# A change to a kernel

A Trainium2 kernel in raw Bass. Each change is traced through the code before it is run; then its result is given, and at the end why.

## The inputs

From the reference program:

~~~python
kernel_name = 'mk_decoder_postln_d1_seqx_r2_d645f7'
~~~

The reference program's inputs, by name, type and shape:

~~~text
x: float32 [32, 100, 512]
ctx_1024: float32 [32, 722, 512]
L0_attn_Wq: float32 [512, 512]
L0_attn_Wk: float32 [512, 512]
L0_attn_Wv: float32 [512, 512]
L0_attn_Wo: float32 [512, 512]
L0_attn_bo: float32 [512]
L0_attn_w: float32 [16]
L0_attn_v: float32 [16]
L0_xattn_Wq: float32 [512, 512]
L0_xattn_bq: float32 [512]
L0_xattn_Wk: float32 [512, 512]
L0_xattn_bk: float32 [512]
L0_xattn_Wv: float32 [512, 512]
L0_xattn_bv: float32 [512]
L0_xattn_Wo: float32 [512, 512]
L0_xattn_bo: float32 [512]
L0_ffn_w_gate: int32 [1536, 512]
L0_ffn_w_up: int32 [1536, 512]
L0_ffn_w_down: int32 [512, 1536]
~~~

## The kernel

This version passes the check below. Parts that the changes do not touch are left out, as marked.

~~~python
from contextlib import ExitStack
import math
# ... lines 3 to 8 stand in the diff
KD = D // P
KF = F // P
N = B * T
GT = 640
NG = N // GT
TT = GT // P
HALF = GT // 2
# ... lines 16 to 31 left out
def wait(eng, sem, value):
    if isinstance(value, int) and value <= 0:
        return
    eng.wait_ge(sem, value)
# ... lines 36 to 38 left out
def later(g):
    return not isinstance(g, int) or g > 0
def col(base, width):
    return slice(base, base + width) if isinstance(base, int) else bass.ds(base, width)
# ... lines 43 to 50 left out
class Split:
    def __init__(self, sb, name, shape):
        self.parts = [sb(name + "_high", shape, F32R), sb(name + "_low", shape, F32R)]
    def __getitem__(self, part):
        return self.parts[part]
def split_weights(raws, targets, staging, sem_loaded, sem_high, sem_low, present=0):
# ... lines 57 to 59 left out
    def load(sp, which=every):
# ... lines 61 to 64 left out
    def high(act, which=every, chunks=range(KD)):
        for n in which:
            for k in chunks:
                wait(act, sem_loaded[n % 2], loaded(n))
                act.activation(targets[n][0][:, k, :], staging[n % 2][:, k, :], ACT.Copy).then_inc(sem_high, 1)
    def low(dve, which=every, chunks=range(KD)):
        for n in which:
            for k in chunks:
                wait(dve, sem_high, KD * n + k + 1)
                wait(dve, sem_loaded[n % 2], loaded(n))
                dve.tensor_tensor(targets[n][1][:, k, :], staging[n % 2][:, k, :],
                                  targets[n][0][:, k, :].bitcast(F32), ALU.subtract).then_inc(sem_low, 1)
    return load, high, low
def phase_self_attention(nc, sem, passed, xT, wq, wk, wv, w, v, v_d, rows_d, o_d, x, bo, bq, x1_d, cq_d, raws, cross_w,
                         w_gate, w_up, w_down, biggest, ctxT):
    next_w = raws[0:2]
    HALVES = 2 * KD
    UNITS = 2 * HALVES + TT
# ... lines 83 to 86 left out
    RING = 3
# ... lines 88 to 97 left out
    with ExitStack() as ctx, ExitStack() as of_attention, ExitStack() as of_units, ExitStack() as of_outputs:
        def sb(name, shape, dt=F32):
            return of_attention.enter_context(nc.sbuf_tensor("A_" + name, shape, dt))
        def right(held, name, shape, dt=F32):
            return held.enter_context(nc.sbuf_tensor(name, shape, dt, side="right"))
        def unit_sb(name, shape, dt=F32):
            return right(of_units, "A_" + name, shape, dt)
        def out_sb(name, shape, dt=F32):
            return right(of_outputs, "C_" + name, shape, dt)
# ... lines 107 to 112 left out
        W = [Split(unit_sb, n, [P, KD, D]) for n in ("wq", "wk", "wv")]
        wv_raw = unit_sb("wv_raw", [P, KD, D])
        xraw = unit_sb("xraw", [P, KD, GT])
        xs = [Split(unit_sb, f"x{i}", [P, KD, GT]) for i in range(2)]
# ... lines 117 to 131 left out
        late_turned = nc.alloc_sbuf_tensor_at("A_late_turned", [P, BLOCKS, H, 32], F32, offset=nc.sbuf_base)
# ... lines 133 to 156 left out
        def block_of(r):
            h = 0 if r < HALVES else 1
            r -= 0 if h == 0 else HALVES + 2
# ... lines 160 to 162 left out
        def slot(s, i):
            first, last = units_before(s), units_before(s + 1)
            return range(min(first + i, last), min(first + i + 1, last) if i < 3 else last)
# ... lines 166 to 175 left out
        def beyond(n):
            first = n * HALF // T * T
            return first + T - n * HALF if n % RING == 0 and 0 < first < n * HALF else 0
        def last_unit(b):
            g, r = divmod(b * T + T - 1, GT)
            return UNITS * g + (HALVES - 1 if r < HALF else 2 * HALVES + 1)
# ... lines 182 to 188 left out
        oraw, os = out_sb("oraw", [P, KD, GT]), Split(out_sb, "o", [P, KD, GT])
        xb = out_sb("xb", [P, TT, D])
        stats = [out_sb(f"stats{i}", [P, 6]) for i in range(2)]
        mv = [out_sb(f"mv{i}", [P, 2]) for i in range(2)]
        var_eps = [out_sb(f"var_eps{i}", [P, 1]) for i in range(2)]
        rstd = [out_sb(f"rstd{i}", [P, 1]) for i in range(2)]
# ... lines 195 to 197 left out
        late_wq = Split(lambda n, shape, dt: right(of_outputs, n, shape, dt), "cross_wq", [P, KD, D])
        r = [out_sb(f"r{i}", [P, D]) for i in range(2)]
        early_wo = Split(lambda n, shape, dt: right(of_outputs, n, shape, dt), "self_wo", [P, KD, D])
        norm_w = [early_wo, late_wq]
        of_attention.close()
        x1s = Split(out_sb, "x1s", [P, KD, GT])
# ... lines 204 to 211 stand in the diff
        ps_q = [ps_s[:, 2, :], ps_s[:, 3, :], ps_t[:, :], ps_o[:, :]]
        b_loaded = sem("C_b_loaded")
        w_loaded_c = [sem("C_w_loaded0"), sem("C_w_loaded1")]
# ... lines 215 to 225 left out
        biggest_done = sem("C_biggest_done")
        assert KD <= NG - 1
        with nc.Block() as block:
            c_load, c_high, c_low = split_weights([r.rearrange("(k p) n -> p k n", p=P) for r in raws], norm_w + cross,
                                                  [t[:, :, :] for t in staging], w_loaded_c, w_high_c, w_low_c, present=2)
            @block.sync
            def _(sp):
                x_cols = xT.rearrange("(k p) t -> p k t", p=P)
                o_tiled = o_d.rearrange("(m p) t -> p m t", p=P)
                def load_x(g):
# ... lines 236 to 238 left out
                    sp.dma_start(xraw[:, :, :], x_cols[:, :, col(g * GT, GT)]).then_inc(x_loaded, 16)
                def store_unit(u):
                    g, r = divmod(u, UNITS)
                    if r in V_UNIT:
                        n = TT * g + V_UNIT.index(r)
                        sp.wait_ge(unit_out, u + 1)
                        sp.dma_start(v_d[col(n * P, P), :], v_out[n % V_RING]).then_inc(v_stored[n % V_RING], 16)
                def load_v(b):
# ... lines 247 to 249 left out
                    sp.dma_start(vs[b % 3][:, :], v_d[col(b * T, T), :]).then_inc(v_loaded[b % 3], 16)
# ... lines 251 to 261 left out
                def store_o(b):
                    sp.wait_ge(o_done, b + 1)
                    sp.dma_start(o_tiled[:, :, col(b * T, T)], oo[b % 2][:, :, :]).then_inc(o_stored[b % 2], 16)
                def load_o(g, halves=(0, 1)):
                    for h in halves:
                        tiles = FIRST_TILES[h]
                        sp.wait_ge(o_low, TT * (g - 1) + tiles.stop)
                        first, end = tiles.start * P, tiles.stop * P
                        sp.dma_start(oraw[:, :, first:end],
                                     o_d.rearrange("(k p) t -> p k t", p=P)[:, :, g * GT + first:g * GT + end])\
                          .then_inc(o_loaded[h], 16)
                def load_x1(g, halves=(0, 1)):
                    for h in halves:
                        tiles = FIRST_TILES[h]
                        sp.wait_ge(r_done, TT * (g - 1) + tiles.stop)
                        first, end = tiles.start * P, tiles.stop * P
                        sp.dma_start(xb[:, tiles.start:tiles.stop, :],
                                     x[g * GT + first:g * GT + end, :].rearrange("(i p) n -> p i n", p=P))\
                          .then_inc(xb_loaded[h], 16)
                def store(g):
                    sp.wait_ge(x1_done, TT * (g + 1))
                    sp.dma_start(x1_d[col(g * GT, GT), :].rearrange("(i p) n -> p i n", p=P), x1[:, :, :])\
                      .then_inc(x1_stored, 16)
                def store_q(g):
                    for m in range(KD):
                        sp.wait_ge(qf_done, QU * g + 2 * (m + 1))
                        sp.dma_start(cq_d.rearrange("(m p) t -> p m t", p=P)[:, m, col(g * GT, GT)],
                                     qo[:, m, :]).then_inc(q_stored, 16)
                def load_ints(g):
                    for j, w in enumerate((w_gate, w_up, w_down)):
                        wait(sp, biggest_done, 3 * (g - 1) + j + 1)
                        if j < 2:
                            src, dst = w[col(g * P, P), :], ints[j][:, :]
                        else:
                            src = w[col(g * (KF // KD * P), KF // KD * P), :].rearrange("(a p) n -> p a n", p=P)
                            dst = ints[j][:, :].rearrange("p (a n) -> p a n", n=D)
                        sp.dma_start(dst, src).then_inc(int_loaded[j], 16)
                for h in range(2):
# ... lines 300 to 302 left out
                    sp.dma_start(xraw[:, :, h * HALF:(h + 1) * HALF], x_cols[:, :, col(h * HALF, HALF)])\
# ... lines 304 to 316 left out
                for a in range(4):
                    sheared = bass.AP(tensor=rows_d.tensor, offset=a * T * 2 * T + T - 1,
# ... lines 319 to 321 left out
                for m in range(4):
                    sp.dma_start(staging[0][HD * m:HD * (m + 1), :, :],
                                 next_w[0][col(m * P, P), :].rearrange("(j d) n -> d j n", j=4)).then_inc(next_loaded, 16)
# ... lines 325 to 374 left out
                for g in range(NG - 1):
# ... lines 376 to 383 left out
                    if g == 2:
                        sp.wait_ge(w_low_c, 4 * KD)
                        for k in range(KD):
                            sp.dma_start(ctx0_raw[k], ctxT.rearrange("b (k p) t -> b p k t", p=P)[0, :, k, :])\
# ... lines 388 to 391 left out
            def _(pool):
# ... lines 393 to 398 left out
                def split_x(g, k):
# ... lines 400 to 404 left out
                    pool.tensor_tensor(xs[g % 2][1][:, k, :], xraw[:, k, :], xs[g % 2][0][:, k, :].bitcast(F32),
                                       ALU.subtract).then_inc(x_low, 1)
# ... lines 407 to 423 left out
                def low_o(g, i):
# ... lines 425 to 427 left out
                    pool.tensor_tensor(os[1][:, :, cols], oraw[:, :, cols], os[0][:, :, cols].bitcast(F32),
                                      ALU.subtract).then_inc(o_low, 1)
# ... lines 430 to 438 left out
                pool.tensor_tensor(xs[0][1][:, :, second], xraw[:, :, second], xs[0][0][:, :, second].bitcast(F32),
                                   ALU.subtract).then_inc(x_low, 1)
# ... lines 441 to 464 left out
                for g in range(NG):
                    for i in range(TT):
# ... lines 467 to 469 left out
                        pool.tensor_tensor(rstd[n % 2][:, :], var_eps[n % 2][:, :], minus_half[:, :], ALU.pow)\
# ... lines 471 to 473 left out
                        elif g < 2:
# ... lines 475 to 477 left out
                        add_bias(g + 1, 1)
                    if 1 <= g < NG - 1:
                        for i in range(TT):
# ... lines 481 to 489 stand in the diff
            def _(act):
                def high_w(n, k):
                    if n == 0:
                        act.wait_ge(wq_loaded[k], 16)
                        tile = slice(k * P, (k + 1) * P)
                        act.activation(W[0][0][:, :, tile], staging[0][:, :, tile], ACT.Copy).then_inc(w_high, 1)
# ... lines 496 to 498 left out
                    act.activation(W[n][0][:, k, :], raw[:, k, :], ACT.Copy).then_inc(w_high, 1)
# ... lines 500 to 504 left out
                def take_unit(u):
                    g, r = divmod(u, UNITS)
                    act.wait_ge(unit_done, u + 1)
                    if r in V_UNIT:
                        n = TT * g + V_UNIT.index(r)
                        wait(act, v_stored[n % V_RING], 16 * (n // V_RING))
                        act.activation(v_out[n % V_RING], ps_u[u % 3][:, 0:D], ACT.Copy).then_inc(unit_out, 1)
# ... lines 512 to 515 left out
                    first = half % RING * HALF
                    if beyond(half):
                        act.activation(qk[which][:, m, RING * HALF:RING * HALF + beyond(half)],
                                       ps_u[u % 3][:, 0:beyond(half)], ACT.Copy)
                    act.activation(qk[which][:, m, first:first + HALF], ps_u[u % 3][:, 0:HALF], ACT.Copy).then_inc(unit_out, 1)
# ... lines 521 to 528 left out
                def take_result(b):
                    act.wait_ge(pv_done, b + 1)
                    wait(act, o_stored[b % 2], 16 * (b // 2))
                    act.activation(oo[b % 2][:, :, :], ps_o[:, :].rearrange("p (m t) -> p m t", m=QUADS)[:, :, 0:T],
                                   ACT.Copy).then_inc(o_done, 1)
                def high_o(g, i):
# ... lines 535 to 537 left out
                    act.activation(os[0][:, :, cols], oraw[:, :, cols], ACT.Copy).then_inc(o_high, 1)
                def high_x1(g, i):
# ... lines 540 to 545 left out
                    act.activation(turned_x1(g)[0][:, :, i * P:(i + 1) * P],
                                   ps_tx[n % 2].rearrange("p (k c) -> p k c", k=KD), ACT.Copy).then_inc(th_done, 1)
                act.wait_ge(first_loaded[0], 16)
                for k in range(KD):
                    act.activation(xs[0][0][:, k, 0:HALF], xraw[:, k, 0:HALF], ACT.Copy).then_inc(first_high, 1)
# ... lines 551 to 559 left out
                for s in range(B + 3):
# ... lines 561 to 573 left out
                    if s in WO_STEP:
                        act.wait_ge(next_loaded, 64)
                        c_high(act, [0], [WO_STEP.index(s)])
# ... lines 577 to 582 left out
                    if s == B + 1:
                        act.wait_ge(xwq_loaded, 16)
                        c_high(act, [1])
# ... lines 586 to 588 left out
                for g in range(NG):
# ... lines 590 to 594 left out
                    if g == 0:
                        act.wait_ge(b_freed, 1)
                        act.wait_ge(pv_done, B)
# ... lines 598 to 604 stand in the diff
                def low_w(n):
                    for k in range(KD):
                        dve.wait_ge(w_high, KD * n + k + 1)
                        if n == 0:
                            dve.wait_ge(wq_loaded[k], 16)
                            tile = slice(k * P, (k + 1) * P)
                            dve.tensor_tensor(W[0][1][:, :, tile], staging[0][:, :, tile],
                                              W[0][0][:, :, tile].bitcast(F32), ALU.subtract).then_inc(w_low, 1)
# ... lines 613 to 615 left out
                        dve.tensor_tensor(W[n][1][:, k, :], raw[:, k, :], W[n][0][:, k, :].bitcast(F32),
                                          ALU.subtract).then_inc(w_low, 1)
# ... lines 618 to 659 left out
                def low_o(g, i):
# ... lines 661 to 663 left out
                    dve.tensor_tensor(os[1][:, :, cols], oraw[:, :, cols], os[0][:, :, cols].bitcast(F32),
                                      ALU.subtract).then_inc(o_low, 1)
                def normalise(n):
# ... lines 667 to 671 left out
                    dve.tensor_scalar(x1[:, n % TT, :], r[n % 2][:, :], mv[n % 2][:, 0:1], rstd[n % 2][:, 0:1],
                                      ALU.subtract, ALU.mult).then_inc(x1_done, 1)
                def norm_tile(g, i):
# ... lines 675 to 681 left out
                    dve.bn_stats(stats[s][:, :], r[s][:, :]).then_inc(stat_done, 1)
                    wait_apart(dve, stat_done, n + 1, passed)
                    dve.bn_aggr(mv[s][:, :], stats[s][:, :]).then_inc(mv_done, 1)
                    dve.wait_ge(mv_done, n + 1)
                    dve.tensor_scalar(var_eps[s][:, :], mv[s][:, 1:2], EPS, None, ALU.add).then_inc(eps_done, 1)
# ... lines 687 to 690 left out
                def low_x1(g, i):
                    n = TT * g + i
                    dve.wait_ge(th_done, n + 1)
                    dve.tensor_tensor(turned_x1(g)[1][:, :, i * P:(i + 1) * P],
                                      ps_tx[n % 2].rearrange("p (k c) -> p k c", k=KD),
                                      turned_x1(g)[0][:, :, i * P:(i + 1) * P].bitcast(F32), ALU.subtract)\
                       .then_inc(tl_done, 1)
                def look_at_ints(g, j):
                    dve.wait_ge(int_loaded[j], 16 * g + 16)
                    if g == 0:
                        dve.tensor_reduce(biggest[:, j:j + 1], ints[j][:, :], AX.X, ALU.max,
                                          apply_absolute_value=True).then_inc(biggest_done, 1)
# ... lines 703 to 706 left out
                    dve.wait_ge(biggest_done, 3 * (g - 1) + j + 1)
                    dve.tensor_tensor(biggest[:, j:j + 1], biggest[:, j:j + 1], piece_max[:, j:j + 1], ALU.max)\
                       .then_inc(biggest_done, 1)
# ... lines 710 to 722 left out
                for k in range(KD):
                    dve.wait_ge(first_high, k + 1)
                    dve.tensor_tensor(xs[0][1][:, k, 0:HALF], xraw[:, k, 0:HALF], xs[0][0][:, k, 0:HALF].bitcast(F32),
                                      ALU.subtract).then_inc(first_low, 1)
# ... lines 727 to 733 left out
                for s in range(1, B + 2):
# ... lines 735 to 748 left out
                    if s - 1 in WO_STEP:
                        dve.wait_ge(next_loaded, 64)
                        c_low(dve, [0], [WO_STEP.index(s - 1)])
# ... lines 752 to 765 left out
                c_low(dve, [1], range(2))
                norm_tile(0, 3)
                low_o(1, 2)
                c_low(dve, [1], range(2, KD))
# ... lines 770 to 780 left out
            def _(pe):
# ... lines 782 to 803 left out
                def scores(b):
                    pe.wait_ge(unit_out, last_unit(b) + 1)
                    wait(pe, rel_done, b)
                    first = in_ring(b * T)
                    for m in range(QUADS):
                        for j in range(4):
                            r = slice(HD * j, HD * (j + 1))
                            last = pe.matmul(ps_s[0:T, j, m * T:(m + 1) * T], qk[0][r, m, first:first + T], qk[1][r, m, first:first + T],
# ... lines 812 to 849 left out
                def between(s, i):
# ... lines 851 to 854 left out
                    elif i < 3:
# ... lines 856 to 884 left out
    return cross, ident, minus_half, *largest, ctx0, q_stored
def phase_cross_and_feed_forward(nc, sem, passed, ctxT, cq_d, held, bk, bv, o_d, x1_d, wo, bo, w_gate, w_up, w_down, biggest, out):
    ST = -(-S // P)
    LAST = S - (ST - 1) * P
# ... lines 889 to 895 stand in the diff
    QB = T // BLOCKS
    RUN = ST * 32
    FOURS = (B - 2) // 4
    FOURTH_V_STEP = (5, 7, 8, 9, 11)
    TAIL_STEP = (-2, 1, 2, 3, 6, 6, 9, 9)
    FULL = S - LAST
    THIRD = 32
# ... lines 903 to 912 left out
    TURNED_FREE = {5: QUADS * B - 2, 16: QUADS * B - 1}
    FC = F // KD
    CONVERT_AT = {0: (2,), 1: (3,), 2: (4,), 9: (5,), 11: (6,), 13: (7,), 15: (8,), 17: (9,), 19: (10,), 21: (11,)}
# ... lines 916 to 922 stand in the diff
                self.at, self.end = start, end
            def __call__(self, name, shape, dt=F32):
                held = nc.alloc_sbuf_tensor_at(name, shape, dt, offset=self.at)
                self.at += -(-4 * math.prod(shape[1:]) // 32) * 32
                assert self.at <= self.end
                return held
        rest_size = 104512
        rest_at = (nc.sbuf_usable_end - rest_size) // 32 * 32
# ... lines 931 to 942 stand in the diff
        qs = rest("D_queries", [P, QUADS, BLOCKS, 32])
        vs = [rest("D_values0", [P, ST, D]), None]
        e = [rest(f"D_e{i}", [P, 2, ST * P]) for i in range(2)]
# ... lines 946 to 951 left out
        even = Region(even_at, odd_at)
        acts = Split(even, "E_acts", [P, KD, GT])
        acts_raw = Region(even.at - 4 * KD * GT, even.at)("E_acts_raw", [P, KD, GT])
        bo_b = even("E_bo_b", [P, D])
        middle = Region(raw_at, rest_at)
# ... lines 957 to 975 stand in the diff
        hidden = Region(rest_at, nc.sbuf_usable_end)
        hs = Split(hidden, "E_hidden", [P, KF, GT])
        late_at = hidden.at
# ... lines 979 to 990 left out
        with ExitStack() as of_attention:
            ps_p = [of_attention.enter_context(nc.psum_tensor(f"D_ps_p{i}", [P, 512], F32)) for i in range(2)]
        ps_d, ps_y = psum("E_ps_d"), psum("E_ps_y")
# ... lines 994 to 1000 stand in the diff
        s_done, max_done, exp_done = sem("D_s_done"), sem("D_max_done"), sem("D_exp_done")
        left_bank = sem("D_left_bank")
        inv_done, turn_done = sem("D_inv_done"), sem("D_turn_done")
# ... lines 1004 to 1013 left out
        def of_four(b):
            return (b - 2) // 4, (b - 2) % 4 if 2 <= b < 4 * FOURS + 2 else None
# ... lines 1016 to 1023 left out
        for q in range(FOURS):
# ... lines 1025 to 1041 left out
        turn, unit_count, before = {}, {}, []
# ... lines 1043 to 1050 left out
        def wait_bank(pe, *item):
# ... lines 1052 to 1061 left out
            elif kind == "v":
# ... lines 1063 to 1066 left out
        int_loaded = [sem(f"E_int_loaded{i}") for i in range(SLOTS)]
        int_done = sem("E_int_done")
        all_max, flagged = sem("E_all_max"), sem("E_flagged")
        bo_loaded = sem("E_bo_loaded")
# ... lines 1071 to 1076 stand in the diff
        d_done = sem("E_d_done")
        sum_done = {n: sem("E_sum_" + n) for n in "ab"}
        stat_done = {n: sem("E_stat_" + n) for n in "ab"}
        mv_done = {n: sem("E_mv_" + n) for n in "ab"}
        eps_done = {n: sem("E_eps_" + n) for n in "ab"}
        rstd_done = {n: sem("E_rstd_" + n) for n in "ab"}
        normed = {n: sem("E_norm_" + n) for n in "ab"}
# ... lines 1084 to 1091 left out
        def slot_count(g, i):
            return (TT - i % 2 + 1) // 2 * g + i // 2
        def piece(n):
            if n < 2 * KD:
                return (w_gate, w_up)[n % 2].rearrange("(k p) n -> p k n", p=P)[:, :, n // 2 * FC:(n // 2 + 1) * FC]
            k = (n - 2 * KD) * (KF // KD)
            return w_down[k * P:(k + KF // KD) * P, :].rearrange("(a p) n -> p a n", p=P)
# ... lines 1099 to 1105 stand in the diff
            @block.sync
            def _(sp):
                c_rows = ctxT.rearrange("b (k p) t -> b p k t", p=P)
                o_rows = o_d.rearrange("(m p) t -> p m t", p=P)
                q_rows = cq_d.rearrange("(m p) t -> p m t", p=P)
# ... lines 1111 to 1125 stand in the diff
                def store(b):
                    sp.wait_ge(o_done, QUADS * (b + 1))
                    sp.dma_start(o_rows[:, :, col(b * T, T)], oo[b % 2][:, :, :]).then_inc(stored[b % 2], 16)
# ... lines 1129 to 1137 left out
                def load_o(g):
                    if later(g):
                        sp.wait_ge(o_low, split_before(g))
                    sp.dma_start(oraw[:, :, :], eo_rows[:, :, col(g * GT, GT)]).then_inc(o_loaded, 16)
                def load_x1(g, i):
                    if i % 2 == 0 or later(g) or i > 1:
                        wait(sp, sum_done["a"], TT * g + i - (0 if i == 0 else 1))
                    src = x1_d.rearrange("(t p) n -> t p n", p=P)
                    n = TT * g + i
                    sp.dma_start(x1b[i % 2][:, :], src[n] if isinstance(n, int) else
                                 src[bass.ds(n, 1)].rearrange("a p n -> (a p) n")).then_inc(x1_loaded[i % 2], 16)
# ... lines 1149 to 1155 left out
                def load_first_outputs():
                    sp.wait_ge(u_done, max(unit_count[i] for i in unit_count if i[1] == B - 2))
                    sp.wait_ge(c_low, KD * B)
# ... lines 1159 to 1168 left out
                load_ctx(1, 1)
                sp.wait_ge(q_stored, 64 * NG)
                load_q(0)
# ... lines 1172 to 1178 stand in the diff
                        move(QUADS * b - 1)
                    if b + 2 < B:
# ... lines 1181 to 1206 stand in the diff
                load_weights(2)
                load_weights(3)
                load_o(1)
# ... lines 1210 to 1231 left out
            def _(pool):
                def normalise_first(s):
                    pool.wait_ge(inv_done, 2 * s + 1)
                    head = e[s % 2][:, 0, 0:S]
# ... lines 1236 to 1240 left out
                    pool.tensor_copy(qs[:, m, :, 0:QB], qraw[:, m, :].rearrange("p (a q) -> p a q", a=BLOCKS))\
                        .then_inc(q_done, 1)
                def split_piece(b, k):
# ... lines 1244 to 1269 stand in the diff
                    pool.wait_ge(eps_done[name], n + 1)
                    wait(pool, normed[name], n)
                    pool.tensor_tensor(rstd[name][:, :], var_eps[name][:, :], minus_half[:, :], ALU.pow)\
                        .then_inc(rstd_done[name], 1)
                def low_h(g):
                    for u in range(HU):
                        n, (c, h) = HU * g + u, unit(u)
                        if not later(g) and u == 0:
                            pool.wait_ge(turn_done, 2 * STEPS)
                        if not later(g) and u in TURNED_FREE:
# ... lines 1280 to 1283 left out
                        pool.tensor_tensor(hs[1][:, c, cols], gated[u % 2][:, :], hs[0][:, c, cols].bitcast(F32),
                                           ALU.subtract).then_inc(hl_done, 1)
                def low_of(target, source, sem_high, k, sem_low):
                    pool.wait_ge(sem_high, k + 1)
                    pool.tensor_tensor(target[1][:, k, :], source[:, k, :], target[0][:, k, :].bitcast(F32),
                                       ALU.subtract).then_inc(sem_low, 1)
# ... lines 1290 to 1295 left out
                pool.memset(tails_raw[:, :, :], 0.0).then_inc(t_clear, 1)
                pool.wait_ge(q_stored, 64 * NG)
                for i in range(2):
                    pool.memset(fourth[i][:, :], 0.0).then_inc(consts, 1)
                    pool.memset(e[i][:, :, S:ST * P], 0.0).then_inc(consts, 1)
# ... lines 1301 to 1306 left out
                for s in range(-PAIRS, MAIN):
# ... lines 1308 to 1313 left out
                    for q, k, low in tail_at.get(s, []):
                        split_tails(q, k, low)
# ... lines 1316 to 1337 left out
            def _(act):
                def take_keys(b, u):
                    m, (first, end) = u // 2, HALVES[u % 2]
                    act.wait_ge(u_done, unit_count["k", b, u])
                    wait(act, s_done, QUADS * (b - 1) + m + 1)
                    act.activation(ks[:, m, first:end], bank("k", b, u)[:, 0:end - first], ACT.Identity,
                                   bias=bk_c[:, m:m + 1]).then_inc(k_done, 1)
                def take_values(b, i):
                    rows = P if i < ST - 1 else LAST
# ... lines 1347 to 1349 left out
                    act.activation(vs[b % 2][0:rows, i, :], bank("v", b, i)[0:rows, 0:D], ACT.Copy).then_inc(v_done, 1)
                    if shares(b) and i == ST - 1:
                        q, j = of_four(b)
                        first = THIRD * j
                        size = min(THIRD, LAST - first)
                        act.activation(fourth[q % 2][first:first + size, :],
                                       bank("v", b, i)[P - THIRD:P - THIRD + size, 0:D], ACT.Copy).then_inc(v_done, 1)
# ... lines 1357 to 1362 left out
                def normalise_second(s):
                    act.wait_ge(inv_done, 2 * s + 2)
                    head = e[s % 2][:, 1, 0:S]
                    act.activation(head, head, ACT.Copy, scale=inv[:, 2 * (s % 2) + 1:2 * (s % 2) + 2])\
# ... lines 1367 to 1375 left out
                act.sem_inc(c_high, KD)
# ... lines 1377 to 1396 left out
                def high_o(g):
                    act.wait_ge(o_loaded, 16 * g + 16)
                    if later(g):
                        act.wait_ge(gu_done, HU * g)
                    for i in range(TT):
                        cols = slice(i * P, (i + 1) * P)
                        act.activation(acts[0][:, :, cols], oraw[:, :, cols], ACT.Copy).then_inc(o_high, 1)
                def high_x2(g, i):
                    act.wait_ge(t_done, TT * g + i + 1)
                    act.activation(acts[0][:, :, i * P:(i + 1) * P],
                                   ps_t[i % 2][:, :].rearrange("p (k c) -> p k c", k=KD), ACT.Copy)\
                       .then_inc(th_done, 1)
                def silu_and_high(g, convert):
                    def high(u):
                        c, h = unit(u)
                        if not later(g) and u == 0:
# ... lines 1413 to 1416 left out
                        act.activation(hs[0][:, c, h * HALF:(h + 1) * HALF], gated[u % 2][:, :], ACT.Copy)\
                           .then_inc(hh_done, 1)
                    for u in range(HU):
# ... lines 1420 to 1428 left out
                        if not later(g):
# ... lines 1430 to 1432 left out
                def high_of(target, source, sem_loaded, k, sem_high):
                    act.wait_ge(sem_loaded, 16)
                    act.activation(target[0][:, k, :], source[:, k, :], ACT.Copy).then_inc(sem_high, 1)
# ... lines 1436 to 1446 left out
                def with_weights(tile):
                    def convert(n):
                        act.wait_ge(int_loaded[n % SLOTS], 16 * (n // SLOTS) + 16)
                        act.activation(tile[n][:, :], w_int[n][:, :], ACT.Copy).then_inc(int_done, 1)
# ... lines 1451 to 1473 left out
            def _(dve):
# ... lines 1475 to 1498 left out
                dve.sem_inc(c_low, KD)
# ... lines 1500 to 1520 left out
                def add_and_stats(name, n, add):
# ... lines 1522 to 1524 left out
                    dve.bn_stats(stats[name][:, :], r[name][:, :]).then_inc(stat_done[name], 1)
                    wait_apart(dve, stat_done[name], n + 1, passed)
                    dve.bn_aggr(mv[name][:, :], stats[name][:, :]).then_inc(mv_done[name], 1)
                    dve.wait_ge(mv_done[name], n + 1)
                    dve.tensor_scalar(var_eps[name][:, :], mv[name][:, 1:2], EPS, None, ALU.add)\
                       .then_inc(eps_done[name], 1)
                def normalise(name, n, dst):
                    dve.wait_ge(rstd_done[name], n + 1)
                    dve.tensor_scalar(dst, r[name][:, :], mv[name][:, 0:1], rstd[name][:, 0:1],
                                      ALU.subtract, ALU.mult).then_inc(normed[name], 1)
# ... lines 1535 to 1539 left out
                def third_sum(g, i, down=ps_d):
                    n = TT * g + i
                    dve.wait_ge(d_done, n + 1)
                    add_and_stats("b", n, lambda dst: dve.scalar_tensor_tensor(
                        dst, down[:, :], FSCALE, x2[:, i, :], ALU.mult, ALU.add))
                def third_norm(g, i):
                    wait(dve, out_stored[i % 2], 16 * slot_count(g, i))
                    normalise("b", TT * g + i, y[i % 2][:, :])
                def low_o(g):
                    for i in range(TT):
# ... lines 1550 to 1552 left out
                        dve.tensor_tensor(acts[1][:, :, cols], oraw[:, :, cols], acts[0][:, :, cols].bitcast(F32),
                                          ALU.subtract).then_inc(o_low, 1)
                def low_x2(g, i):
# ... lines 1556 to 1558 left out
                    dve.tensor_tensor(acts[1][:, :, i * P:(i + 1) * P],
                                      ps_t[i % 2][:, :].rearrange("p (k c) -> p k c", k=KD),
                                      acts[0][:, :, i * P:(i + 1) * P].bitcast(F32), ALU.subtract)\
                       .then_inc(tl_done, 1)
                def gate(g):
                    for u in range(HU):
# ... lines 1565 to 1571 left out
                        if not later(g) and u in RESULT_AT:
                            take_result(RESULT_AT[u])
                def body(g):
                    gate(g)
                    low_o(g + 1)
                    for i in range(TT):
# ... lines 1578 to 1580 left out
                        normalise("a", TT * (g + 1) + i, x2[:, i, :])
# ... lines 1582 to 1617 left out
            def _(pe):
                def keys_unit(b, u):
                    m, (first, end) = u // 2, HALVES[u % 2]
                    if u == 0:
                        pe.wait_ge(c_low, KD * (b + 1))
                    wait_bank(pe, "k", b, u)
                    products(pe, bank("k", b, u)[:, 0:end - first], SPLIT, KD,
                             lambda a, k: W[0][a][:, k, m * P:(m + 1) * P],
                             lambda a, k: cs[b % 2][a][:, k, first:end]).then_inc(u_done, 1)
                def values_unit(b, i):
                    rows = P if i < ST - 1 else LAST
                    wait_bank(pe, "v", b, i)
                    if shares(b) and i == ST - 1:
                        pe.wait_ge(t_low, KD * (of_four(b)[0] + 1))
# ... lines 1632 to 1639 left out
                def scores(quad):
# ... lines 1641 to 1646 left out
                    def part(j, a):
                        first, end = a * PART, min(a * PART + PART, S)
# ... lines 1649 to 1775 left out
def build_decoder(nc, x, xT, ctxT, a_wq, a_wk, a_wv, a_wo, a_bo, a_w, a_v,
                  x_wq, x_bq, x_wk, x_bk, x_wv, x_bv, x_wo, x_bo, w_gate, w_up, w_down, out):
    with ExitStack() as ctx:
        def sem(name):
            return ctx.enter_context(nc.semaphore(name))
# ... lines 1781 to 1784 left out
        o_d, x1_d = dram("self_o", [D, N]), dram("x1", [N, D])
        cq_d, co_d = dram("cross_q", [D, N]), dram("cross_o", [D, N])
        biggest = ctx.enter_context(nc.sbuf_tensor("biggest", [P, 3], F32))
        with ExitStack() as outer:
# ... lines 1789 to 1792 left out
            phase_cross_and_feed_forward(nc, sem, passed, ctxT, cq_d, held, x_bk, x_bv, co_d, x1_d, x_wo, x_bo,
# ... lines 1794 to 1824 left out
~~~

## The check

Each version is built for the chip and then run in the instruction-level simulator with its race detector on. The run must end, and the outputs must be finite and agree with the reference within bounds. A version can fail by a data race, a semaphore race, a deadlock, NaN or inf, wrong values, a read of memory that it has not written, or a refusal by the build. The simulator fills memory that was never written with NaN and refuses most reads of bytes that still belong to an earlier tile. The race detector takes semaphore waits and drains, with what follows from them, as order. Queue order serves between TensorE's matmuls and transposes, except in the row-tile case below; on another engine it does not order a compute instruction's write after an earlier compute instruction's read, whatever the distance. It also counts as data races, when nothing orders them, two engines on one PSUM bank and 32-partition quadrant, reads included; two matmuls from different row tiles of one tiling mode into one bank and quadrant; and two Pool instructions in which different Q7 cores both read or both write the same 16 partitions, the cores being counted from each operand's start partition. A wait on an engine's compute instruction covers its earlier compute instructions. Most reads of SBUF or PSUM bytes last written under another tensor's name are refused, padding included.

## Change 1, to the kernel above

~~~diff
--- before.py
+++ after.py
@@ -3,6 +3,7 @@
 import concourse.bass as bass
 from concourse import mybir
 B, T, S, D, H = 32, 100, 722, 512, 16
+ROW = 768
 HD = D // H
 F = 1536
 P = 128
@@ -204,8 +205,8 @@
         ints = [out_sb(f"ints{j}", [P, F], I32) for j in range(3)]
         cross = [Split(cross_w, n, [P, KD, D]) for n in ("cross_wk", "cross_wv")]
         ctx_at = nc.sbuf_base
-        ctx0 = Split(lambda n, shape, dt: nc.alloc_sbuf_tensor_at(n, shape, dt, offset=ctx_at + (n[-3:] == "low") * 4 * KD * S),
-                     "D_ctx0", [P, KD, S])
+        ctx0 = Split(lambda n, shape, dt: nc.alloc_sbuf_tensor_at(n, shape, dt, offset=ctx_at + (n[-3:] == "low") * 4 * KD * ROW),
+                     "D_ctx0", [P, KD, ROW])
         ctx0_raw = [staging[k // 2][:, :, :].rearrange("p k n -> p (k n)")[:, k % 2 * S:(k % 2 + 1) * S] for k in range(KD)]
         ctx0_loaded, ctx0_high, ctx0_low = sem("C_ctx0_loaded"), sem("C_ctx0_high"), sem("C_ctx0_low")
         ps_y, ps_tx = ps_a, [ps_s[:, 0, :], ps_s[:, 1, :]]
@@ -481,9 +482,10 @@
                             low_o(g + 1, i)
                     if 1 <= g < 3:
                         c_low(pool, [g + 1])
+                pool.wait_ge(biggest_done, 3 * KD)
                 for k in range(KD):
                     pool.wait_ge(ctx0_high, k + 1)
-                    pool.tensor_tensor(ctx0[1][:, k, :], ctx0_raw[k], ctx0[0][:, k, :].bitcast(F32), ALU.subtract)\
+                    pool.tensor_tensor(ctx0[1][:, k, 0:S], ctx0_raw[k], ctx0[0][:, k, 0:S].bitcast(F32), ALU.subtract)\
                         .then_inc(ctx0_low, 1)
                 pool.wait_ge(ctx0_low, KD)
             @block.scalar
@@ -598,7 +600,7 @@
                         c_high(act, [2, 3])
                 act.wait_ge(ctx0_loaded, 16 * KD)
                 for k in range(KD):
-                    act.activation(ctx0[0][:, k, :], ctx0_raw[k], ACT.Copy).then_inc(ctx0_high, 1)
+                    act.activation(ctx0[0][:, k, 0:S], ctx0_raw[k], ACT.Copy).then_inc(ctx0_high, 1)
                 act.wait_ge(ctx0_high, KD)
             @block.vector
             def _(dve):
@@ -889,7 +891,7 @@
     PARTS = 3
     PART = -(-S // PARTS)
     BANK_HALF = 256
-    HALVES = ((0, 362), (362, S))
+    HALVES = ((0, ROW // 2), (ROW // 2, S))
     PAIRS = H // 2
     KU = 2 * QUADS
     BLOCKS = P // 32
@@ -916,7 +918,7 @@
     with ExitStack() as ctx:
         W, ident, minus_half, biggest1, biggest_all, inexact, ctx0, q_stored = held
         every_weight = 2 * 2 * KD * D * 4
-        one_ctx = 2 * KD * S * 4
+        one_ctx = 2 * KD * ROW * 4
         low = nc.sbuf_base - every_weight
         class Region:
             def __init__(self, start, end):
@@ -931,12 +933,12 @@
         inputs = Region(nc.sbuf_base, rest_at)
         even_at, odd_at = inputs.at, inputs.at + one_ctx
         inputs.at = odd_at
-        cs = [ctx0, Split(inputs, "D_ctx1", [P, KD, S])]
+        cs = [ctx0, Split(inputs, "D_ctx1", [P, KD, ROW])]
         raw_at = inputs.at
-        craw = [inputs(f"D_craw{i}", [P, S]) for i in range(2)]
-        tails_raw = inputs("D_tails_raw", [P, KD, 3 * P])
         tails = Split(inputs, "D_tails", [P, KD, 3 * P])
         fourth = [inputs(f"D_values_fourth{i}", [P, D]) for i in range(2)]
+        craw = [inputs(f"D_craw{i}", [P, S]) for i in range(2)]
+        tails_raw = inputs("D_tails_raw", [P, 2, 3 * P])
         rest = Region(rest_at, nc.sbuf_usable_end)
         ks = rest("D_keys", [P, QUADS, S])
         qraw = rest("D_qraw", [P, QUADS, T])
@@ -957,19 +959,18 @@
         wos = Split(middle, "E_wo", [P, KD, D])
         wo_raw = Region(middle.at - 4 * KD * D, middle.at)("E_wo_raw", [P, KD, D])
         x1b = [middle(f"E_x1b{i}", [P, D]) for i in range(2)]
-        first_x1 = [*x1b, None, None, middle("E_x1_last", [P, D])]
-        r = {"a": middle("E_r_a", [P, D])}
+        r = {"a": even("E_r_a", [P, D])}
         y = [middle(f"E_y{i}", [P, D]) for i in range(2)]
-        first_x1[2:4] = y
-        stats = {n: even("E_stats_" + n, [P, 6]) for n in "ab"}
-        mv = {n: even("E_mv_" + n, [P, 2]) for n in "ab"}
-        var_eps = {n: even("E_var_eps_" + n, [P, 1]) for n in "ab"}
-        rstd = {n: even("E_rstd_" + n, [P, 1]) for n in "ab"}
+        stats = {n: middle("E_stats_" + n, [P, 6]) for n in "ab"}
+        mv = {n: middle("E_mv_" + n, [P, 2]) for n in "ab"}
+        var_eps = {n: middle("E_var_eps_" + n, [P, 1]) for n in "ab"}
+        rstd = {n: middle("E_rstd_" + n, [P, 1]) for n in "ab"}
         EARLY = 5
         PIECES = 3 * KD
         first, odd = Region(low, even_at), Region(odd_at, raw_at)
         oraw = first("E_oraw", [P, KD, GT])
         x2 = first("E_x2", [P, TT, D])
+        first_x1 = [t[:, :] for t in (*x1b, *y)] + [x2[:, TT - 1, :]]
         r["b"] = odd("E_r_b", [P, D])
         gated = [odd(f"E_gated{i}", [P, HALF]) for i in range(2)]
         early_at = first.at, odd.at
@@ -994,7 +995,7 @@
         b_loaded, consts = sem("D_b_loaded"), sem("D_consts")
         c_loaded = [sem("D_c_loaded0"), sem("D_c_loaded1")]
         c_high, c_low = sem("D_c_high"), sem("D_c_low")
-        t_loaded, t_high, t_low = sem("D_t_loaded"), sem("D_t_high"), sem("D_t_low")
+        t_loaded, t_high, t_low = [sem("D_t_loaded0"), sem("D_t_loaded1")], sem("D_t_high"), sem("D_t_low")
         t_clear = sem("D_t_clear")
         q_loaded, q_done = sem("D_q_loaded"), sem("D_q_done")
         u_done, k_done, v_done = sem("D_u_done"), sem("D_k_done"), sem("D_v_done")
@@ -1071,6 +1072,7 @@
         o_loaded = sem("E_o_loaded")
         o_high, o_low = sem("E_o_high"), sem("E_o_low")
         x1_loaded, x1b_done = [sem("E_x1_loaded0"), sem("E_x1_loaded1")], sem("E_x1b_done")
+        x1_last_loaded = sem("E_x1_last_loaded")
         y_done, t_done, th_done, tl_done = (sem("E_" + n) for n in ("y_done", "t_done", "th_done", "tl_done"))
         gu_done, silu_done, h_done, hh_done, hl_done = (sem("E_" + n) for n in
                                                         ("gu_done", "silu_done", "h_done", "hh_done", "hl_done"))
@@ -1099,7 +1101,7 @@
         def split_before(g):
             return KD + TT * (g - 1) if isinstance(g, int) else g * TT + (KD - TT)
         def x1_rows(g, i):
-            return (x1b[i % 2] if later(g) else first_x1[i])[:, :]
+            return x1b[i % 2][:, :] if later(g) else first_x1[i]
         def place(t, n):
             return t[n][:, :].rearrange("p (k n) -> p k n", n=FC if n < 2 * KD else D)
         with nc.Block() as block:
@@ -1111,15 +1113,16 @@
                 def load_ctx(b, k):
                     wait(sp, c_low, KD * b + k - 1)
                     sp.dma_start(craw[k % 2][:, :], c_rows[b, :, k, :]).then_inc(c_loaded[k % 2], 16)
-                def load_tails(q):
-                    wait(sp, t_low, KD * q)
+                def load_tails(q, k):
+                    n = KD * q + k
+                    wait(sp, t_low, n - 1)
                     for i in range(3):
-                        sp.dma_start(tails_raw[:, :, i * P:i * P + LAST], c_rows[4 * q + 2 + i, :, :, FULL:S])\
-                          .then_inc(t_loaded, 16)
+                        sp.dma_start(tails_raw[:, k % 2, i * P:i * P + LAST], c_rows[4 * q + 2 + i, :, k, FULL:S])\
+                          .then_inc(t_loaded[k % 2], 16)
                     for i in range(3):
                         first, end = FULL + THIRD * i, min(FULL + THIRD * (i + 1), S)
-                        sp.dma_start(tails_raw[:, :, (i + 1) * P - THIRD:(i + 1) * P - THIRD + end - first],
-                                     c_rows[4 * q + 5, :, :, first:end]).then_inc(t_loaded, 16)
+                        sp.dma_start(tails_raw[:, k % 2, (i + 1) * P - THIRD:(i + 1) * P - THIRD + end - first],
+                                     c_rows[4 * q + 5, :, k, first:end]).then_inc(t_loaded[k % 2], 16)
                 def load_q(b):
                     wait(sp, q_done, QUADS * b)
                     sp.dma_start(qraw[:, :, :], q_rows[:, :, col(b * T, T)]).then_inc(q_loaded, 16)
@@ -1172,7 +1175,8 @@
                 load_ctx(1, 2)
                 load_ctx(1, 3)
                 sp.wait_ge(t_clear, 1)
-                load_tails(0)
+                load_tails(0, 0)
+                load_tails(0, 1)
                 for b in range(B - 1):
                     load_q(b + 1)
                     if b > 0:
@@ -1181,26 +1185,35 @@
                         load_ctx(b + 2, 0)
                         load_ctx(b + 2, 1)
                     move(QUADS * b)
+                    if b % 4 == 1 and b // 4 < FOURS:
+                        load_tails(b // 4, 3)
                     if b > 0:
                         store(b - 1)
                     if b + 2 == B:
                         load_first_outputs()
                     if b % 4 == 3 and (b + 1) // 4 < FOURS:
-                        load_tails((b + 1) // 4)
+                        load_tails((b + 1) // 4, 0)
+                        load_tails((b + 1) // 4, 1)
                     move(QUADS * b + 1)
                     if b + 2 < B:
                         load_ctx(b + 2, 2)
                         load_ctx(b + 2, 3)
                     move(QUADS * b + 2)
+                    if b % 4 == 0 and b // 4 < FOURS:
+                        load_tails(b // 4, 2)
                 last = QUADS * B - 1
                 move(last - 4)
                 sp.dma_start(bo_b[:, :], bo.rearrange("(a n) -> a n", a=1).broadcast_to([P, D])).then_inc(bo_loaded, 16)
-                for i in range(TT):
-                    sp.dma_start(first_x1[i][:, :], x1_d[col(i * P, P), :]).then_inc(x1_loaded[i % 2], 16)
+                def load_first_x1(i):
+                    sp.dma_start(first_x1[i], x1_d[col(i * P, P), :])\
+                      .then_inc(x1_loaded[i % 2] if i < TT - 1 else x1_last_loaded, 16)
+                for i in range(TT - 1):
+                    load_first_x1(i)
                 move(last - 3)
                 store(B - 2)
                 move(last - 2)
                 sp.wait_ge(u_done, len(unit_count))
+                load_first_x1(TT - 1)
                 load_weights(0)
                 load_weights(1)
                 move(last - 1)
@@ -1244,26 +1257,28 @@
                     if k == 0:
                         wait(pool, u_done, max((unit_count[i] for i in unit_count if i[1] == b - 2), default=0))
                     wait_apart(pool, c_loaded[k % 2], 32 * (b - 1) + 16 * (k // 2) + 16, passed)
-                    pool.tensor_copy(cs[b % 2][0][:, k, :], craw[k % 2][:, :]).then_inc(c_high, 1)
+                    pool.tensor_copy(cs[b % 2][0][:, k, 0:S], craw[k % 2][:, :]).then_inc(c_high, 1)
                     pool.wait_ge(c_high, KD * b + k + 1)
-                    pool.tensor_tensor(cs[b % 2][1][:, k, :], craw[k % 2][:, :],
-                                       cs[b % 2][0][:, k, :].bitcast(F32), ALU.subtract).then_inc(c_low, 1)
+                    pool.tensor_tensor(cs[b % 2][1][:, k, 0:S], craw[k % 2][:, :],
+                                       cs[b % 2][0][:, k, 0:S].bitcast(F32), ALU.subtract).then_inc(c_low, 1)
                 def split_tails(q, k, low):
                     if k == 0 and not low:
                         wait(pool, u_done, unit_count["v", 4 * q, ST - 1] if q else 0)
-                        pool.wait_ge(t_loaded, 96 * (q + 1))
                     if not low:
-                        pool.tensor_copy(tails[0][:, k, :], tails_raw[:, k, :]).then_inc(t_high, 1)
+                        pool.wait_ge(t_loaded[k % 2], 96 * (2 * q + k // 2 + 1))
+                        pool.tensor_copy(tails[0][:, k, :], tails_raw[:, k % 2, :]).then_inc(t_high, 1)
                     else:
                         pool.wait_ge(t_high, KD * q + k + 1)
-                        pool.tensor_tensor(tails[1][:, k, :], tails_raw[:, k, :], tails[0][:, k, :].bitcast(F32),
+                        pool.tensor_tensor(tails[1][:, k, :], tails_raw[:, k % 2, :], tails[0][:, k, :].bitcast(F32),
                                            ALU.subtract).then_inc(t_low, 1)
                 last = QUADS * B - 1
                 def add_bias(g, i):
                     if later(g):
-                        pool.wait_ge(x1_loaded[i % 2], 16 * slot_count(g, i) + 16)
+                        pool.wait_ge(x1_loaded[i % 2], 16 * slot_count(g, i) + 16 * (i % 2))
+                    elif i == TT - 1:
+                        pool.wait_ge(x1_last_loaded, 16)
                     else:
-                        pool.wait_ge(x1_loaded[i % 2], 16 * slot_count(1, i % 2))
+                        pool.wait_ge(x1_loaded[i % 2], 16 * ((TT - 1) // 2))
                     rows = x1_rows(g, i)
                     pool.tensor_tensor(rows, rows, bo_b[:, :], ALU.add).then_inc(x1b_done, 1)
                 def rstd_of(name, n):
~~~

### Trace

1. Hunks in order.
 - `ROW = 768` is new.
 - ctx0 becomes [P, KD, ROW], its low half at `ctx_at + 4*KD*ROW`.
 - Pool gains `pool.wait_ge(biggest_done, 3 * KD)`; ctx0 writes are cut to `0:S`, on ACT too.
 - `HALVES` splits at 384.
 - `one_ctx` uses ROW.
 - cs[1] is widened; tails and fourth now come before craw and tails_raw; tails_raw shrinks to two slots.
 - `r["a"]` moves to `even`, the statistics to `middle`; the fifth first x1 tile is `x2[:, TT - 1, :]`.
 - `t_loaded` becomes a pair; `x1_last_loaded` is new; `x1_rows` returns APs.
 - `load_tails(q, k)` loads one k, in new SP places.
 - The x1 load is split, and the counts of `split_tails` and `add_bias` change.

2. ctx0 in phase 1. Each half is 4*768*4 = 12288 bytes, 24576 together, against 23104 before. `ints` are the last right-side tiles, hence the lowest, so the end of ctx0 may reach ints[2]. Does Pool overwrite ints that DVE still reads? `biggest_done` rises once per (g, j): at g = 0 by the reduce, later by the `ALU.max` that waits on `3 * (g - 1) + j + 1`. Four pieces give 12 = 3*KD, so the wait covers every reduce and thus every int load. ACT's high part ends at 9216 + 2888 = 12104, bytes previously inside ctx0 low and far below ints. Can the wait hang? It stands after all of Pool's group work, and the printed DVE scan needs only int loads and its own earlier counts. Closed.

3. Keys. Halves are 384 and 338 columns; both fit a 512-float bank, and the ends still stop at S = 722. Pad columns 722 to 767 are never written; printed reads stop at `end`. The values slices are left out, but their row count is `LAST` = 82, ending at 722.

4. Space in phase 2, from even_at. Contexts take 49152; tails 12288; fourth 4096; craw 2*2912 = 5824; tails_raw 3072: total 74432. The old total was 46208 + 5824 + 6144 + 12288 + 4096 = 74560, so it shrinks. `even` holds 20480 + 2048 + 2048 = 24576, exactly its size, and the assertion is `<=`. `middle` holds wos 16384, x1b 4096, y 4096 and eight 32-byte statistics, 24832; the inputs alone show at least 25408 available. `odd` only grows. No refusal here.

5. Moved buffers at the phase start. craw now lies at 65536 to 71360 and tails_raw at 71360 to 74432. The memset of tails_raw and the first craw loads precede `q_stored`; do they hit qo, still being stored? Right-side tiles upward from about 24 KB: ints 18432, x1s 20480, early_wo 16384, r 4096, late_wq 16384. That puts both buffers in early_wo, by about 5 KB at the upper side, and no tile declared after late_wq is qo in the printed lines. early_wo is read by PE for the output projection, earlier than x1s, which the old craw and tails_raw overlaid. What ends the first block is the same order for both; the exact base is not printed, so a small remainder stays open.

6. Tail slots. `load_tails(q, k)` waits `t_low >= n - 1`, n = 4q + k. For q = 0: k = 0, 1 skip; k = 2 waits 1, the low of k = 0, the last reader of slot 0; k = 3 waits 2. For q = 1: k = 0 waits 3, k = 1 waits 4. Each call posts 6*16 = 96; Pool waits 96*(2q + k//2 + 1): q = 0 gives 96, 192; q = 6, k = 3 gives 1344 = 14*96. The next load on a slot is issued only after the low that follows the wait, so no foreign increment can meet it. The columns no DMA fills (14 per block at most) stay zero from the full memset, identical in both slots.

7. Can SP and Pool block each other? `TAIL_STEP` is unchanged, its table left out. High of k = 0 waits for the value unit of b = 4q, last at step 8(4q - 1) + 11 = 8*4q + 3 if `V_STEP` ends at 11 and counts from 8(b - 1). An offset of -2 then fits base 8(4q + 1), step 8*4q + 6. Lows of k = 0 and 1 fall at base + 1 and + 3; k = 2 at base + 6; k = 3 at base + 9. SP issues (q, 2) at the end of b = 4q, waiting for base + 1, and (q, 3) after `move(QUADS * b)` of b = 4q + 1, that is quad steps base and base + 1, waiting for base + 3. Both come before Pool's need unless the turn lags by about eight steps. Delayed behind them are `move(4b - 1)`, `load_q` and the next context loads, all wanted later. No cycle appears, though `move` is left out.

8. Reuse at the end. wo_raw now covers bytes 8192 to 16384 of `middle`, which include both fourth tiles. The last reader is batch 29. At b = 30 SP runs `store(b - 1)`, waiting o_done 120, before `load_first_outputs`, so the PV of batch 29 is over. The wo load is in left-out lines; the old layout put that buffer over tails_raw and tails, so it also had to come late. x1b and y cover craw and tails_raw: SP has waited `c_low` = 128, and a Pool increment covers Pool's earlier tail reads, which batch 26 needed before the last pieces could start. Statistics lie in tails_raw too, written by DVE and Pool long after.

9. r["a"] at 22528 to 24576 overlays ctx0 low. Its first write follows y_done from PE, after all unit matmuls; the Trainium skill says MATMULs complete in program order. Ordered.

10. The x2 tile. `x2[:, 4, :]` lies at low + 18432, inside the high value weights. Its load follows `sp.wait_ge(u_done, len(unit_count))`, so no matmul still reads them. Pool waits `x1_last_loaded` 16, adds the bias in place, DVE sums it, and `normalise` overwrites it only after `rstd_done`, which follows the sum through the statistics. The bytes are written under E_x2 before any read. Does Pool reach add_bias(0, 4) before normalising quad last - 2, which SP needs first? Its call site is left out; it also needs bo, loaded after move(last - 4), and follows y work at the tail. No printed cycle.

11. x1 counts. Group 0 puts 32 on each slot: `16 * ((TT - 1) // 2)` = 32. Group 1, i = 0: 16*3 + 0 = 48 = 32 + 16; i = 1: 16*2 + 16 = 48; i = 4: 16*5 = 80 = 32 + 3*16. Group 2, i = 0: 96 = 80 + 16. Correct. `load_x1(1, 0)` waits sum 5, after all first-group reads.

12. The sums are exact where they bind and each moved buffer meets a printed wait. The riskiest new access is the x2 load over the value weights, closed by the u_done wait; what remains is the SP order around the tail loads, a deadlock at worst. The forecast is a pass.

Verdict before the run: it passes the check (chance of passing: 80 in 100).

### Result

The version passed the check. It also gave the right result on a Trainium2 chip.

## Why change 1 passed

A near version failed with a semaphore race:

~~~text
SemaphoreRace: SP (I-10316) increments semaphore 228:E_x1_loaded0 from 32 to 48 and is not ordered after Pool (I-12204)'s wait for it >= 32, which can be met by SP (I-10281) (incremented it to 16), SP (I-10283) (incremented it to 32) and also by SP (I-10283) (incremented it to 32) and this update: on hardware the wait may pass after either.
~~~

From that version to this one:

~~~diff
--- before.py
+++ after.py
@@ -1073,4 +1073,5 @@
         o_high, o_low = sem("E_o_high"), sem("E_o_low")
         x1_loaded, x1b_done = [sem("E_x1_loaded0"), sem("E_x1_loaded1")], sem("E_x1b_done")
+        x1_last_loaded = sem("E_x1_last_loaded")
         y_done, t_done, th_done, tl_done = (sem("E_" + n) for n in ("y_done", "t_done", "th_done", "tl_done"))
         gu_done, silu_done, h_done, hh_done, hl_done = (sem("E_" + n) for n in
@@ -1205,5 +1206,6 @@
                 sp.dma_start(bo_b[:, :], bo.rearrange("(a n) -> a n", a=1).broadcast_to([P, D])).then_inc(bo_loaded, 16)
                 def load_first_x1(i):
-                    sp.dma_start(first_x1[i], x1_d[col(i * P, P), :]).then_inc(x1_loaded[i % 2], 16)
+                    sp.dma_start(first_x1[i], x1_d[col(i * P, P), :])\
+                      .then_inc(x1_loaded[i % 2] if i < TT - 1 else x1_last_loaded, 16)
                 for i in range(TT - 1):
                     load_first_x1(i)
@@ -1272,5 +1274,10 @@
                 last = QUADS * B - 1
                 def add_bias(g, i):
-                    pool.wait_ge(x1_loaded[i % 2], 16 * (slot_count(g, i) + 1 if later(g) or i == TT - 1 else (TT - 1) // 2))
+                    if later(g):
+                        pool.wait_ge(x1_loaded[i % 2], 16 * slot_count(g, i) + 16 * (i % 2))
+                    elif i == TT - 1:
+                        pool.wait_ge(x1_last_loaded, 16)
+                    else:
+                        pool.wait_ge(x1_loaded[i % 2], 16 * ((TT - 1) // 2))
                     rows = x1_rows(g, i)
                     pool.tensor_tensor(rows, rows, bo_b[:, :], ALU.add).then_inc(x1b_done, 1)
~~~

The easiest place to break is the fifth first-group x1 tile. It now lies in `x2[:, TT - 1, :]`, so its load moved behind `sp.wait_ge(u_done, len(unit_count))`, after the other four. Before the change, all five loads were issued together and Pool waited for a slot's total, `16 * slot_count(1, i % 2)`: 48 on the even slot and 32 on the odd one.

In the near version the fifth load still used `x1_loaded[0]`, while `add_bias` for tiles 0 and 2 waited only for 32. The message names that: SP I-10316 raises E_x1_loaded0 from 32 to 48 and is not ordered after Pool I-12204's wait for 32. In that version 32 to 48 is the slot's third load, hence the fifth tile. The `u_done` wait orders SP after PE's units, not after Pool's wait and not after the two increments which that wait counts.

The message gives the rule: a wait that either an earlier update or a later unordered one can meet is a race. The DMA skill page gives the chip's reason: a later DMA's early engine increments can fill an earlier one's count.

Here `x1_last_loaded` keeps the late increment off the slot. The next increment of that slot, in `load_x1(1, 0)`, waits `sum_done["a"]` for 5. With one load fewer on the even slot, `16 * slot_count(g, i) + 16 * (i % 2)` gives 48 for tile 0 of group 1, which is 32 + 16.

The trace in hindsight. The forecast was right. Step 11 decided it: its counts are right and `load_x1(1, 0) waits sum 5` closes the next increment. It did not ask why the fifth load has its own semaphore; step 10 treated that load's bytes and Pool's order, not why its increment left the slot.

Step 4's "at least 25408 available" holds: the old inputs, 74560, passed the same assertion, and less the new contexts, 49152, they leave 25408. Step 6 is false in "14 per block at most": the third block gets 82 + 18 of 128 columns, leaving 28; the memset covers them.

Step 5 guessed the right-side base. Step 7 guessed how `TAIL_STEP` maps to highs and lows. Steps 8, 9 and 10 partly rested on left-out call sites. The run settles that none of these doubts gave a fault the check found.

To carry over. When one of several DMA loads that share a semaphore is moved later, check for every wait for the smaller count that its increment is ordered after that wait or after the increments which the wait counts; if it is ordered after neither, give it its own semaphore and recount the later waits on the old one.
